# A change to a kernel

A Trainium2 kernel in Tile for eight cores. Each change is traced through the code before it is run; then its result is given, and at the end why.

## The inputs

From the reference program:

~~~python
kernel_name = 'mk_prb_d1_jaxref_r4_b65854'
~~~

The reference program's inputs, by name, type and shape, before any split over the cores:

~~~text
L0_attn_x: bfloat16 [2, 2048, 512]
L0_attn_in_proj_w: bfloat16 [2048, 512]
L0_attn_conv_w: bfloat16 [1024, 4]
L0_attn_conv_b: bfloat16 [1024]
L0_attn_x_proj_w: bfloat16 [1296, 1024]
L0_attn_dt_proj_w: bfloat16 [16, 16]
L0_attn_dt_proj_b: bfloat16 [16]
L0_attn_A_log: bfloat16 [16]
L0_attn_D: bfloat16 [16]
L0_attn_out_proj_w: bfloat16 [512, 1024]
L0_ffn_w1: bfloat16 [1408, 512]
L0_ffn_w2: bfloat16 [1408, 512]
L0_ffn_w3: bfloat16 [512, 1408]
~~~

## The kernel

This version passes the check below.

~~~python
import numpy as np
import ml_dtypes
from concourse import mybir
import concourse.bass as bass
BF = mybir.dt.bfloat16
F32 = mybir.dt.float32
AF = mybir.ActivationFunctionType
OP = mybir.AluOpType
PS = bass.MemoryType.PSUM
AX = mybir.AxisListType
def input_shard_spec():
    eight = (("core_a", "core_b", "hbm"), None)
    return {
        "L0_attn_in_proj_w": eight,
        "L0_ffn_w1": eight,
        "L0_ffn_w2": eight,
        "L0_ffn_w3": eight,
        "L0_attn_out_proj_w": eight,
    }
def _consts():
    bf = ml_dtypes.bfloat16
    k = np.arange(128)
    tri = (k[:, None] <= k[None, :]).astype(np.float32)
    cbf = np.concatenate([np.eye(128, dtype=np.float32), tri], axis=1).astype(bf)
    col = np.arange(2048) // 128
    r = np.arange(64)
    ind = np.where(((r % 32)[:, None] == col[None, :]) & (r % 32 < 16)[:, None], -1.0, 0.0).astype(bf)
    lsel = np.zeros((8, 512), np.float32)
    for e in range(2):
        for c in range(4):
            lsel[e * 4 + c, c * 128:(c + 1) * 128] = 1.0
    pc = np.zeros((8, 8), np.float32)
    for rank in range(8):
        q = rank % 4
        pc[rank, 0] = 1.0 if q > 0 else 0.0
        for j in range(3):
            pc[rank, 1 + j] = 0.0 if j < q else -30000.0
        pc[rank, 4] = 1.0 if q > 1 else 0.0
        pc[rank, 5] = 1.0 if q > 2 else 0.0
    return tri, cbf, ind, lsel.astype(bf), pc
def kernel(tc, ins, outs):
    nc = tc.nc
    out = outs[0].rearrange("b s d -> (b s) d")
    x = ins["L0_attn_x"].rearrange("b s d -> (b s) d")
    win, wxp = ins["L0_attn_in_proj_w"], ins["L0_attn_x_proj_w"]
    tri_d, cbf_d, ind_d, lsel_d, pc_d = (nc.inline_tensor(a, name=n) for a, n in zip(
        _consts(), ("k_tri", "k_cbf", "k_ind", "k_lsel", "k_pc")))
    stg = nc.dram_tensor("stg", [8, 128, 1056], BF)
    cst_d = nc.dram_tensor("cst_d", [2, 16, 512], BF)
    V, A, G, T, S = nc.vector, nc.scalar, nc.gpsimd, nc.tensor, nc.sync
    def heads(ap, n=8):
        return ap.rearrange("p (h q) -> p h q", h=n)
    def over(ap, n=8):
        return ap.unsqueeze(2).to_broadcast([128, n, 64])
    with (
        tc.tile_pool(name="P", bufs=1) as P,
        tc.tile_pool(name="W", bufs=2) as W,
        tc.tile_pool(name="mm", bufs=5, space=PS) as MM,
        tc.tile_pool(name="sm", bufs=3, space=PS) as SM,
    ):
        e_win = [P.tile([128, 8, 512], BF, name=f"e_win{i}", tag=f"t_win{i}") for i in range(2)]
        e_wx = P.tile([128, 8, 1024], BF, name="e_wx", tag="t_wx")
        e_wbc = P.tile([128, 8, 256], BF, name="e_wbc", tag="t_m3")
        e_w12 = P.tile([128, 8, 1408], BF, name="e_w12")
        e_w3o = P.tile([128, 8, 1216], BF, name="e_w3o")
        e_gam = P.tile([128, 8, 4], F32, name="e_gam")
        outg = nc.dram_tensor("outg", [4, 8, 128, 512], BF)
        shared = [e_win[0][:], e_win[1][:], e_wx[:], e_wbc[:], e_w12[:], e_w3o[:], e_gam[:], stg[:], outg[:]]
        with (
            tc.collective(replica_groups=[list(range(8))], shared_outs=shared, sems=12) as cc,
            tc.manual_schedule(engines={mybir.EngineType.PE, mybir.EngineType.Activation, mybir.EngineType.DVE,
                                        mybir.EngineType.Pool}),
        ):
            sems = list(cc.sems)
            def bcast(dst, src, acq=None, pat="R p f -> S p R f"):
                s = sems.pop(0)
                inc = cc.remote_dma_broadcast_einops(dst, src, remote_sem=s, repeat=pat)
                cc.wait_inc(s, inc, acquire=[dst if acq is None else acq])
            A.preload_act_table_set("natural_log_exp_and_others")
            pid = S.partition_id()
            natw = P.tile([128, 2, 512], BF, name="natw", tag="t_xd0")
            cbf = P.tile([128, 256], BF, name="cbf")
            ident, trib = cbf[:, 0:128], cbf[:, 128:256]
            A.dma_start(out=cbf[:], in_=cbf_d[:, :])
            A.dma_start(out=natw[:], in_=win.rearrange("(i p) d -> p i d", p=128))
            nat12 = P.tile([88, 4, 512], BF, name="nat12", tag="t_m0")
            nat3 = P.tile([64, 1408], BF, name="nat3")
            nato = P.tile([64, 1024], BF, name="nato")
            xt = P.tile([128, 5, 512], BF, name="xt")
            V.memset(xt[:, 4, :], 0.0)
            xr = x[bass.ds(pid * 512, 512), :].rearrange("(t p) d -> p t d", p=128)
            pcb = P.tile([128, 8], F32, name="pcb")
            cwr = P.tile([8, 5, 128], BF, name="cwr")
            natx = P.tile([128, 1024], BF, name="natx", tag="t_f0")
            natbc = P.tile([32, 1024], BF, name="natbc", tag="t_f2")
            wdt = P.tile([16, 1024], BF, name="wdt")
            dtwT = P.tile([16, 16], BF, name="dtwT")
            rows = P.tile([128, 48], BF, name="rows")
            S.dma_start(out=xt[0:3, 4, :], in_=x[bass.ds((pid * 512 + 4093) % 4096, 3), :])
            S.dma_start(out=xt[:, 0:2, :], in_=xr[:, 0:2])
            S.dma_start(out=xt[:, 2:4, :], in_=xr[:, 2:4])
            S.dma_start(out=cwr[:, 0:4, :].rearrange("m a b -> m (a b)"),
                        in_=ins["L0_attn_conv_w"].rearrange("(m p) k -> m (p k)", p=128))
            S.dma_start(out=cwr[:, 4, :], in_=ins["L0_attn_conv_b"][:].rearrange("(m p) -> m p", p=128))
            S.dma_start(out=pcb[:], in_=pc_d[bass.ds(pid, 1), :].to_broadcast([128, 8]))
            A.dma_start(out=nat12[:, 0:2, :], in_=ins["L0_ffn_w1"].rearrange("(b p) d -> p b d", p=88))
            A.dma_start(out=nat12[:, 2:4, :], in_=ins["L0_ffn_w2"].rearrange("(b p) d -> p b d", p=88))
            def late_loads(gate):
                A.copy(nat3[0:1, 0:1], gate)
                S.dma_start(out=nat3[:], in_=ins["L0_ffn_w3"][:, :])
                S.dma_start(out=natbc[:], in_=wxp[bass.ds(pid * 32 + 1040, 32), :])
                S.dma_start(out=natx[:], in_=wxp[bass.ds(pid * 128, 128), :])
                with nc.allow_non_contiguous_dma(reason="small weights"):
                    S.dma_start(out=wdt[:], in_=wxp[1024:1040, :])
                    S.dma_start(out=dtwT[:], in_=ins["L0_attn_dt_proj_w"].rearrange("h r -> r h"))
                for i, nm in enumerate(("L0_attn_dt_proj_b", "L0_attn_A_log", "L0_attn_D")):
                    S.dma_start(out=rows[:, i * 16:(i + 1) * 16], in_=ins[nm][:].partition_broadcast(128))
                S.dma_start(out=nato[:], in_=ins["L0_attn_out_proj_w"][:, :])
                S.dma_start(out=tri[:], in_=tri_d[:, :])
                S.dma_start(out=rx[0:64, :], in_=ind_d[:, :])
                S.dma_start(out=lx[64:72, :], in_=lsel_d[:, :])
            tri = P.tile([128, 128], F32, name="tri")
            ones = P.tile([128, 128], F32, name="ones")
            V.memset(ones[:], 1.0)
            rx = P.tile([72, 2048], BF, name="rx")
            lx = P.tile([72, 512], BF, name="lx")
            V.memset(lx[:], 0.0)
            gs = P.tile([128, 4], F32, name="gs")
            V.memset(gs[:], 0.0)
            junk = P.tile([88, 1408], BF, name="junk", tag="t_xd2")
            for i in range(2):
                pt = SM.tile([128, 512], BF, name="pt", tag="s")
                for kt in range(4):
                    T.transpose(pt[:, kt * 128:(kt + 1) * 128], natw[:, i, kt * 128:(kt + 1) * 128], ident)
                mw = P.tile([128, 512], BF, name=f"mw{i}")
                A.copy(mw[:], pt[:])
                if i == 0:
                    late_loads(mw[0:1, 0:1])
                bcast(e_win[i][:], mw[:])
            pcw = SM.tile([128, 5, 8], BF, name="pcw", tag="s")
            for k in range(5):
                src = cwr[:, 0:4, :].rearrange("m a b -> m (a b)").rearrange("m (p k) -> m k p", k=4)[:, k] if k < 4 \
                    else cwr[:, 4, :]
                T.transpose(pcw[:, k, :], src, ident[0:8, 0:8])
            cw = P.tile([128, 5, 8], F32, name="cw")
            st = P.tile([128, 5, 6], F32, name="st")
            mv = P.tile([128, 5, 2], F32, name="mv")
            rstd = P.tile([128, 5], F32, name="rstd")
            xn = P.tile([128, 5, 512], BF, name="xn", tag="t_m2")
            xT = P.tile([128, 4, 512], BF, name="xT")
            xTh = P.tile([128, 4, 4], BF, name="xTh")
            def xnorm(t):
                V.tensor_scalar(xn[:, t, :], xt[:, t, :], mv[:, t, 0:1], rstd[:, t:t + 1], OP.subtract, OP.mult)
            def xtrans(hf):
                pt = SM.tile([128, 4, 256], BF, name="pt", tag="s")
                for t in range(2):
                    for kt in range(4):
                        T.transpose(pt[:, kt, t * 128:(t + 1) * 128],
                                    xn[:, hf * 2 + t, kt * 128:(kt + 1) * 128], ident)
                return pt
            def gpart(i):
                if i < 2:
                    A.activation(junk[:, 0:1024].rearrange("p (a b) -> p a b", a=2), nat12[:, 2 * i:2 * i + 2, :],
                                 AF.Abs, accum_out=gs[0:88, i:i + 1])
                else:
                    A.activation(junk[0:64, :], nat3[:], AF.Abs, accum_out=gs[0:64, 2:3])
            V.bn_stats(out=st[:, 4, :], in_=xt[:, 4, :])
            for t in range(4):
                V.bn_stats(out=st[:, t, :], in_=xt[:, t, :])
            for t in range(5):
                V.bn_aggr(out=mv[:, t, :], in_=st[:, t, :])
            V.tensor_scalar(rstd[:], mv[:, :, 1], 1e-5, None, OP.add)
            gpart(0)
            A.activation(rstd[:], rstd[:], AF.Ln)
            A.activation(rstd[:], rstd[:], AF.Exp, scale=-0.5)
            gpart(1)
            A.preload_act_table_set("silu_and_others")
            V.tensor_copy(cw[:], pcw[:])
            xnorm(0)
            xnorm(1)
            p0 = xtrans(0)
            xnorm(2)
            xnorm(3)
            V.tensor_copy(xT[:, :, 0:256], p0[:])
            p1 = xtrans(1)
            V.tensor_copy(xT[:, :, 256:512], p1[:])
            V.tensor_scalar(rstd[:, 4:5], rstd[:, 4:5], pcb[:, 0:1], None, OP.mult)
            xnorm(4)
            pt = SM.tile([128, 4, 4], BF, name="pt", tag="s")
            for kt in range(4):
                T.transpose(pt[:, kt, :], xn[0:4, 4, kt * 128:(kt + 1) * 128], ident[0:4, 0:4])
            V.tensor_copy(xTh[:], pt[:])
            rowf = P.tile([128, 48], F32, name="rowf")
            def wi(z, m, kt):
                return e_win[m % 2][:, z * 4 + m // 2, kt * 128:(kt + 1) * 128]
            xb = P.tile([128, 8, 520], BF, name="xb", tag="t_m1")
            xbr = P.tile([128, 8, 512], BF, name="xbr", tag="t_xbr")
            sz = P.tile([128, 8, 512], BF, name="sz")
            dtW = P.tile([128, 8, 16], BF, name="dtW")
            mwx = P.tile([128, 8, 128], BF, name="mwx", tag="t_f1")
            mwbc = P.tile([128, 32, 8], BF, name="mwbc")
            conv = []
            def halo(par):
                ph = SM.tile([128, 4, 4], F32, name="ph", tag="s")
                for i in range(4):
                    for kt in range(4):
                        T.matmul(ph[:, i, :], lhsT=wi(0, 2 * i + par, kt), rhs=xTh[:, kt, :], start=kt == 0, stop=kt == 3)
                V.tensor_copy(xb[:, par:8:2, 1:4], ph[:, :, 0:3])
            def in_x(m):
                pm = MM.tile([128, 512], F32, name="pm", tag="m")
                for kt in range(4):
                    T.matmul(pm[:], lhsT=wi(0, m, kt), rhs=xT[:, kt, :], start=kt == 0, stop=kt == 3)
                A.copy(xb[:, m, 4:516], pm[:])
                if m < 2:
                    halo(m)
                t3 = W.tile([128, 512], BF, name="t3", tag="b1k", bufs=8)
                G.tensor_scalar(t3[:], xb[:, m, 4:516], cw[:, 3, m:m + 1], cw[:, 4, m:m + 1], OP.mult, OP.add)
                tk = []
                for k in range(3):
                    t_ = W.tile([128, 512], BF, name=f"t{k}", tag="b1k", bufs=8)
                    V.tensor_scalar(t_[:], xb[:, m, 1 + k:513 + k], cw[:, k, m:m + 1], None, OP.mult)
                    tk.append(t_)
                V.tensor_tensor(tk[0][:], tk[0][:], tk[1][:], OP.add)
                V.tensor_tensor(tk[2][:], tk[2][:], t3[:], OP.add)
                V.tensor_tensor(tk[0][:], tk[0][:], tk[2][:], OP.add)
                conv.append((m, tk[0]))
            def silu_x():
                m, t_ = conv.pop(0)
                A.activation(xbr[:, m, :], t_[:], AF.Silu)
            def in_z(m):
                pm = MM.tile([128, 512], F32, name="pm", tag="m")
                for kt in range(4):
                    T.matmul(pm[:], lhsT=wi(1, m, kt), rhs=xT[:, kt, :], start=kt == 0, stop=kt == 3)
                A.activation(sz[:, m, :], pm[:], AF.Silu)
            in_x(0)
            in_x(2)
            silu_x()
            in_x(4)
            silu_x()
            in_x(6)
            silu_x()
            pt = SM.tile([128, 8, 32], BF, name="pt", tag="s")
            for kt in range(8):
                T.transpose(pt[:, kt, :], natbc[:, kt * 128:(kt + 1) * 128], ident[0:32, 0:32])
            A.copy(mwbc[:].rearrange("p i k -> p k i"), pt[:])
            bcast(e_wbc[:], mwbc[:].rearrange("p a b -> p (a b)"))
            in_x(1)
            silu_x()
            pt = SM.tile([128, 8, 128], BF, name="pt", tag="s")
            for kt in range(8):
                T.transpose(pt[:, kt, :], natx[:, kt * 128:(kt + 1) * 128], ident)
            A.copy(mwx[:], pt[:])
            bcast(e_wx[:], mwx[:].rearrange("p a b -> p (a b)"))
            in_x(3)
            silu_x()
            in_x(5)
            silu_x()
            in_x(7)
            silu_x()
            in_z(0)
            gpart(2)
            bcast(e_gam[:], gs[:])
            in_z(2)
            silu_x()
            in_z(4)
            in_z(6)
            in_z(1)
            pw = SM.tile([128, 8, 16], F32, name="pw", tag="s")
            for kt in range(8):
                T.matmul(pw[:, kt, :], lhsT=wdt[:, kt * 128:(kt + 1) * 128], rhs=dtwT[:], start=True, stop=True)
            V.tensor_copy(dtW[:], pw[:])
            V.tensor_copy(rowf[:], rows[:])
            in_z(3)
            in_z(5)
            in_z(7)
            gsum = P.tile([128, 4], F32, name="gsum")
            thr = P.tile([128, 4], F32, name="thr")
            nthr = P.tile([128, 4], F32, name="nthr")
            qt = P.tile([88, 3456], BF, name="qt", tag="t_win1")
            q12 = qt[:, 0:2048].rearrange("p (a b) -> p a b", a=4)
            q3 = qt[0:64, 2048:3456]
            Drow = P.tile([128, 1024], BF, name="Drow")
            def quant():
                V.tensor_reduce(gsum[:], e_gam[:].rearrange("p r k -> p k r"), AX.X, OP.add)
                pg = SM.tile([128, 4], F32, name="pg", tag="s")
                T.matmul(pg[:], lhsT=ones[:], rhs=gsum[:], start=True, stop=True)
                V.tensor_scalar(thr[:], pg[:], 1.0 / 720896.0, 1e-8, OP.mult, OP.add)
                V.tensor_scalar(nthr[:], thr[:], -0.5, None, OP.mult)
                V.tensor_scalar(thr[:], thr[:], 0.5, None, OP.mult)
                for i in range(2):
                    G.tensor_scalar(q12[:, 2 * i:2 * i + 2, :], nat12[:, 2 * i:2 * i + 2, :], thr[0:88, i:i + 1], None,
                                    OP.is_gt)
                G.tensor_copy(heads(Drow[:], 16), over(rowf[:, 32:48], 16))
                G.tensor_scalar(q3, nat3[:], thr[0:64, 2:3], None, OP.is_gt)
            def quant12():
                for i in range(2):
                    V.scalar_tensor_tensor(q12[:, 2 * i:2 * i + 2, :], nat12[:, 2 * i:2 * i + 2, :], nthr[0:88, i:i + 1],
                                           q12[:, 2 * i:2 * i + 2, :], OP.is_lt, OP.subtract)
                mw12 = P.tile([128, 16, 4, 2, 11], BF, name="mw12", tag="t_m3")
                for hf in range(2):
                    pt = SM.tile([128, 2, 352], BF, name="pt", tag="s")
                    for k in range(2):
                        kt = hf * 2 + k
                        for a in range(4):
                            T.transpose(pt[:, k, a * 88:(a + 1) * 88], q12[:, a, kt * 128:(kt + 1) * 128],
                                        ident[0:88, 0:88])
                        V.tensor_scalar(mw12[:, :, kt].rearrange("p i w j -> p w i j"),
                                        pt[:, k, :].rearrange("p (w i j) -> p w i j", w=2, i=16), -1.0, None, OP.mult)
                bcast(e_w12[:], mw12[:].rearrange("p a b c d -> p (a b c d)"))
            def quant3():
                V.scalar_tensor_tensor(q3, nat3[:], nthr[0:64, 2:3], q3, OP.is_lt, OP.subtract)
                mw3o = P.tile([128, 19, 64], BF, name="mw3o", tag="t_m1")
                q3v = q3.rearrange("p (h j) -> p j h", j=11)
                pt = SM.tile([128, 8, 64], BF, name="pt", tag="s")
                for j in range(8):
                    T.transpose(pt[:, j, :], nato[:, j * 128:(j + 1) * 128], ident[0:64, 0:64])
                A.copy(mw3o[:, 11:19, :], pt[:])
                pt = SM.tile([128, 11, 64], BF, name="pt", tag="s")
                for j in range(11):
                    T.transpose(pt[:, j, :], q3v[:, j], ident[0:64, 0:64])
                V.tensor_scalar(mw3o[:, 0:11, :], pt[:], -0.5, None, OP.mult)
                bcast(e_w3o[:], mw3o[:].rearrange("p a b -> p (a b)"))
            wxv = e_wx[:].rearrange("p r (k c) -> p r k c", k=8)
            wbcv = e_wbc[:].rearrange("p r (i k) -> p (r i) k", k=8)
            kord = (0, 2, 4, 6, 1, 3, 5, 7)
            pd = SM.tile([128, 4, 16], F32, name="pd", tag="s")
            for t in range(4):
                for kt in kord:
                    T.matmul(pd[:, t, :], lhsT=xbr[:, kt, t * 128:(t + 1) * 128], rhs=dtW[:, kt, :],
                             start=kt == 0, stop=kt == 7)
            v = P.tile([128, 4, 16], F32, name="v")
            V.tensor_tensor(v[:], pd[:], rowf[:, 0:16].unsqueeze(1).to_broadcast([128, 4, 16]), OP.add)
            av = P.tile([128, 4, 16], F32, name="av")
            nA = P.tile([128, 16], F32, name="nA")
            A.preload_act_table_set("natural_log_exp_and_others")
            A.activation(nA[:], rowf[:, 16:32], AF.Exp)
            A.activation(av[:], v[:], AF.Abs)
            A.activation(av[:], av[:], AF.Exp, scale=-1.0)
            A.activation(av[:], av[:], AF.Ln, bias=1.0)
            dt = P.tile([128, 4, 16], F32, name="dt")
            V.scalar_tensor_tensor(dt[:], v[:], 0.0, av[:], OP.max, OP.add)
            a_ = P.tile([128, 4, 16], F32, name="a_")
            V.scalar_tensor_tensor(a_[:], dt[:], -1.0, nA[:].unsqueeze(1).to_broadcast([128, 4, 16]), OP.mult, OP.mult)
            bc = []
            for i in range(2):
                pm = MM.tile([128, 512], F32, name="pm", tag="m")
                for kt in kord:
                    T.matmul(pm[:], lhsT=wbcv[:, i * 128:(i + 1) * 128, kt], rhs=xbr[:, kt, :],
                             start=kt == 0, stop=kt == 7)
                t_ = P.tile([128, 512], BF, name=f"bc{i}")
                A.copy(t_[:], pm[:])
                bc.append(t_)
            BT, CT = bc
            Xdt, Xw, DX, F, M = [], [], [], [None], []
            def x_proj(t):
                xd = P.tile([128, 1024], BF, name=f"xd{t}", tag=f"t_xd{t}")
                xw = P.tile([128, 1024], BF, name=f"xw{t}", tag=f"t_xw{t}")
                dx = P.tile([128, 1024], BF, name=f"dx{t}")
                for g in range(2):
                    gs_ = slice(g * 512, (g + 1) * 512)
                    pm = MM.tile([128, 512], F32, name="pm", tag="m")
                    for kt in range(8):
                        T.matmul(pm[:], lhsT=xbr[:, kt, t * 128:(t + 1) * 128], rhs=wxv[:, 4 * g:4 * g + 4, kt, :],
                                 start=kt == 0, stop=kt == 7)
                    xp = W.tile([128, 512], BF, name="xp", tag="b1k", bufs=8)
                    A.copy(xp[:], pm[:])
                    hs = slice(t * 16 + 8 * g, t * 16 + 8 * g + 8)
                    V.tensor_tensor(heads(xw[:, gs_]), heads(pm[:]), over(wdt_[:, hs]), OP.mult)
                    V.tensor_tensor(heads(xd[:, gs_]), heads(pm[:]), over(dt[:, t, 8 * g:8 * g + 8]), OP.mult)
                    G.tensor_tensor(dx[:, gs_], xp[:], Drow[:, gs_], OP.mult)
                Xdt.append(xd)
                Xw.append(xw)
                DX.append(dx)
            def state(c):
                dst = msg[:, 0:1024] if c == 3 else P.tile([128, 1024], BF, name=f"F{c + 1}", tag=f"t_f{c}")[:]
                for g in range(2):
                    gs_ = slice(g * 512, (g + 1) * 512)
                    pm = MM.tile([128, 512], F32, name="pm", tag="m")
                    T.matmul(pm[:], lhsT=Btok[:, c, :], rhs=Xw[c][:, gs_], start=True, stop=True)
                    if c == 0:
                        A.copy(dst[:, gs_], pm[:])
                    else:
                        tmp = W.tile([128, 512], F32, name="ftmp", tag="f2k", bufs=6)
                        G.tensor_tensor(heads(tmp[:]), heads(F[c][:, gs_]), over(dch[:, c, 8 * g:8 * g + 8]), OP.mult)
                        V.tensor_tensor(dst[:, gs_], tmp[:], pm[:], OP.add)
                F.append(dst)
            def scores(i):
                c, g = divmod(i, 4)
                if g == 0:
                    M.append(P.tile([128, 2048], BF, name=f"M{c}", tag=f"t_m{(0, 2, 3, 1)[c]}"))
                gs_ = slice(g * 512, (g + 1) * 512)
                pm = MM.tile([128, 512], F32, name="pm", tag="m")
                T.matmul(pm[:], lhsT=lx[:, c * 128:(c + 1) * 128], rhs=rx[:, gs_], start=True, stop=True)
                r_ = W.tile([128, 512], F32, name="r_", tag="f2k", bufs=6)
                A.activation(r_[:], pm[:], AF.Relu, scale=-1.0)
                l_ = W.tile([128, 512], BF, name="l_", tag="b1k", bufs=8)
                A.activation(l_[:], r_[:], AF.Exp, scale=-1.0)
                V.tensor_tensor(heads(M[c][:, gs_], 4), heads(l_[:], 4),
                                Gm[:, c, :].unsqueeze(1).to_broadcast([128, 4, 128]), OP.mult)
            hid = P.tile([128, 11, 512], BF, name="hid", tag="t_wx")
            w12v = e_w12[:].rearrange("p r (i k w j) -> p (r i) k w j", k=4, w=2, j=11)
            def ffn(j):
                p1 = MM.tile([128, 512], F32, name="pm", tag="m")
                p2 = MM.tile([128, 512], F32, name="pm", tag="m")
                for w_, p_ in ((0, p1), (1, p2)):
                    for kt in range(4):
                        T.matmul(p_[:], lhsT=w12v[:, :, kt, w_, j], rhs=xT[:, kt, :], start=kt == 0, stop=kt == 3)
                th = W.tile([128, 512], BF, name="th", tag="b1k", bufs=8)
                A.activation(th[:], p1[:], AF.Tanh, scale=0.5)
                V.scalar_tensor_tensor(hid[:, j, :], th[:], 1.0, p2[:], OP.add, OP.mult)
            quant()
            pcs = SM.tile([128, 2, 64], F32, name="pcs", tag="s")
            af = a_[:].rearrange("p c h -> p (c h)")
            T.matmul(pcs[:, 0, :], lhsT=tri[:], rhs=af, start=True, stop=True)
            T.matmul(pcs[:, 1, :], lhsT=ones[:], rhs=af, start=True, stop=True)
            pct = SM.tile([16, 512], F32, name="pct", tag="s")
            for c in range(4):
                T.matmul(pct[:, c * 128:(c + 1) * 128], lhsT=a_[:, c, :], rhs=tri[:], start=True, stop=True)
            cs = P.tile([128, 2, 64], F32, name="cs")
            V.tensor_copy(cs[:], pcs[:])
            V.tensor_copy(lx[0:16, :], pct[:])
            V.tensor_tensor(lx[32:48, :], pct[:], lx[0:16, :], OP.subtract)
            S.dma_start(out=cst_d[0], in_=lx[0:16, :])
            S.dma_start(out=cst_d[1], in_=lx[32:48, :])
            for e in range(2):
                S.dma_start(out=rx[64 + 4 * e:68 + 4 * e, :].rearrange("c (h l) -> c h l", h=16),
                            in_=cst_d[e].rearrange("h (c l) -> c h l", c=4))
            wdec = P.tile([128, 64], F32, name="wdec")
            V.tensor_tensor(wdec[:], cs[:, 1, :], cs[:, 0, :], OP.subtract)
            A.activation(wdec[:], wdec[:], AF.Exp)
            wdt_ = P.tile([128, 64], F32, name="wdt_")
            V.tensor_tensor(wdt_[:], wdec[:], dt[:].rearrange("p c h -> p (c h)"), OP.mult)
            dch = P.tile([128, 4, 16], F32, name="dch")
            A.activation(dch[:].rearrange("p c h -> p (c h)"), cs[:, 1, :], AF.Exp)
            ecs = P.tile([128, 64], F32, name="ecs")
            A.activation(ecs[:], cs[:, 0, :], AF.Exp)
            msg = P.tile([128, 1056], BF, name="msg")
            V.tensor_reduce(msg[:, 1024:1056].bitcast(F32), cs[:, 1, :].rearrange("p (c h) -> p h c", c=4), AX.X, OP.add)
            pch = P.tile([128, 4, 16], F32, name="pch")
            V.tensor_copy(pch[:, 1, :], cs[:, 1, 0:16])
            for c in range(2, 4):
                V.tensor_tensor(pch[:, c, :], pch[:, c - 1, :], cs[:, 1, (c - 1) * 16:c * 16], OP.add)
            A.activation(pch[:, 1:4, :], pch[:, 1:4, :], AF.Exp)
            Btok = P.tile([128, 4, 128], BF, name="Btok")
            pt = SM.tile([128, 4, 128], BF, name="pt", tag="s")
            for c in range(4):
                T.transpose(pt[:, c, :], BT[:, c * 128:(c + 1) * 128], ident)
            A.copy(Btok[:], pt[:])
            Gm = P.tile([128, 4, 128], BF, name="Gm")
            x_proj(0)
            pgm = SM.tile([128, 4, 128], F32, name="pgm", tag="s")
            for c in range(4):
                cs_ = slice(c * 128, (c + 1) * 128)
                T.matmul(pgm[:, c, :], lhsT=BT[:, cs_], rhs=CT[:, cs_], start=True, stop=True)
            V.tensor_tensor(Gm[:], pgm[:], trib.unsqueeze(1).to_broadcast([128, 4, 128]), OP.mult)
            quant12()
            x_proj(1)
            state(0)
            quant3()
            scores(0)
            scores(1)
            x_proj(2)
            state(1)
            for i in range(2, 5):
                scores(i)
            x_proj(3)
            state(2)
            for i in range(5, 7):
                scores(i)
            ffn(0)
            state(3)
            bcast(stg[:], msg[:], pat="R p f -> S R p f")
            for j in range(1, 6):
                ffn(j)
                scores(6 + j)
            sin = P.tile([128, 3, 1056], BF, name="sin")
            S.dma_start(out=sin[:], in_=stg[bass.ds((pid // 4) * 4, 3), :, :].rearrange("r p f -> p r f"))
            Tj = [sin[:, j, 1024:1056].bitcast(F32) for j in range(3)]
            ew = P.tile([128, 3, 16], F32, name="ew")
            V.tensor_scalar(ew[:, 0, :], Tj[1], pcb[:, 4:5], pcb[:, 1:2], OP.mult, OP.add)
            V.scalar_tensor_tensor(ew[:, 0, :], Tj[2], pcb[:, 5:6], ew[:, 0, :], OP.mult, OP.add)
            V.tensor_scalar(ew[:, 1, :], Tj[2], pcb[:, 5:6], pcb[:, 2:3], OP.mult, OP.add)
            V.tensor_scalar(ew[:, 2, :], Tj[2], 0.0, pcb[:, 3:4], OP.mult, OP.add)
            A.activation(ew[:], ew[:], AF.Exp)
            Sc = [P.tile([128, 1024], BF, name=f"S{c}", tag=f"t_xw{c}") for c in range(4)]
            def carry0(g):
                gs_ = slice(g * 512, (g + 1) * 512)
                tj = []
                for j in range(3):
                    t_ = W.tile([128, 512], F32, name="t0", tag="f2k", bufs=6)
                    (G if j == 1 else V).tensor_tensor(heads(t_[:]), heads(sin[:, j, gs_]),
                                                       over(ew[:, j, 8 * g:8 * g + 8]), OP.mult)
                    tj.append(t_)
                V.tensor_tensor(tj[0][:], tj[0][:], tj[2][:], OP.add)
                V.tensor_tensor(Sc[0][:, gs_], tj[0][:], tj[1][:], OP.add)
            def carry(c, g):
                gs_ = slice(g * 512, (g + 1) * 512)
                E = V if g == 0 else G
                t_ = W.tile([128, 512], F32, name="t0", tag="f2k", bufs=6)
                E.tensor_tensor(heads(t_[:]), heads(Sc[0][:, gs_]), over(pch[:, c, 8 * g:8 * g + 8]), OP.mult)
                E.tensor_tensor(Sc[c][:, gs_], t_[:], F[c][:, gs_], OP.add)
            Yg = P.tile([128, 8, 512], BF, name="Yg", tag="t_xbr")
            w3v = e_w3o[:].rearrange("p r (j i) -> p j r i", j=19)
            outv = out.rearrange("(r t p) d -> t r p d", t=4, p=128)
            YX = []
            YXall = P.tile([128, 4, 1024], BF, name="yx", tag="t_win0")
            def y_off(c):
                yx = YXall[:, c, :]
                for g in range(2):
                    gs_ = slice(g * 512, (g + 1) * 512)
                    po = MM.tile([128, 512], F32, name="pm", tag="m")
                    T.matmul(po[:], lhsT=CT[:, c * 128:(c + 1) * 128], rhs=Sc[c][:, gs_], start=True, stop=True)
                    yt = W.tile([128, 512], BF, name="yt", tag="b1k", bufs=8)
                    V.tensor_tensor(heads(yt[:]), heads(po[:]), over(ecs[:, c * 16 + 8 * g:c * 16 + 8 * g + 8]), OP.mult)
                    G.tensor_tensor(yx[:, gs_], yt[:], DX[c][:, gs_], OP.add)
                YX.append(yx)
            def y_all(c):
                cs_ = slice(c * 128, (c + 1) * 128)
                for hf in range(2):
                    py = MM.tile([128, 4, 128], F32, name="py", tag="m")
                    for jj in range(4):
                        j = 4 * hf + jj
                        T.matmul(py[:, jj, :], lhsT=YX[c][:, j * 128:(j + 1) * 128], rhs=ident, start=True, stop=False,
                                 skip_group_check=True)
                        for h2 in range(2):
                            h = 2 * j + h2
                            T.matmul(py[64 * h2:64 * h2 + 64, jj, :], lhsT=Xdt[c][:, h * 64:(h + 1) * 64],
                                     rhs=M[c][:, h * 128:(h + 1) * 128], start=False, stop=True, skip_group_check=True)
                    V.tensor_tensor(Yg[:, 4 * hf:4 * hf + 4, cs_], py[:], sz[:, 4 * hf:4 * hf + 4, cs_], OP.mult)
            PO = []
            def ffn_down(t):
                po = MM.tile([128, 512], F32, name="pm", tag="m")
                for j in range(11):
                    T.matmul(po[:], lhsT=hid[:, j, t * 128:(t + 1) * 128], rhs=w3v[:, j], start=j == 0, stop=False)
                PO.append(po)
            def o_proj(t):
                po = PO[t]
                for j in range(8):
                    T.matmul(po[:], lhsT=Yg[:, j, t * 128:(t + 1) * 128], rhs=w3v[:, 11 + j], start=False, stop=j == 7)
                o_ = W.tile([128, 512], BF, name="o_", tag="b1k", bufs=8)
                V.tensor_tensor(o_[:], po[:], xt[:, t, :], OP.add)
                bcast(outg[t], o_[:], pat="R p f -> S R p f")
                S.dma_start(out=outv[t], in_=outg[t])
            carry0(0)
            carry0(1)
            ffn(6)
            scores(12)
            for c in range(1, 4):
                carry(c, 0)
                carry(c, 1)
                ffn(6 + c)
                scores(12 + c)
            y_off(0)
            ffn(10)
            y_off(1)
            ffn_down(0)
            y_all(0)
            ffn_down(1)
            y_off(2)
            y_all(1)
            o_proj(0)
            ffn_down(2)
            y_off(3)
            y_all(2)
            o_proj(1)
            ffn_down(3)
            y_all(3)
            o_proj(2)
            o_proj(3)
~~~

## The check

Each version is built for the chip and then run in the instruction-level simulator with its race detector on. The run must end, and the outputs must be finite and agree with the reference within bounds. A version can fail by a data race, a semaphore race, a deadlock, NaN or inf, wrong values, a read of memory that it has not written, or a refusal by the build. The simulator fills memory that was never written with NaN and refuses most reads of bytes that still belong to an earlier tile. Tile gives a tile its slot at its first write; tiles of one tag take their slots in the order in which the code first writes them, while other ready work may be reordered; a deadlock over slots is found when the kernel is built. The race detector takes semaphore waits and drains, with what follows from them, as order. Queue order serves between TensorE's matmuls and transposes, except in the row-tile case below; on another engine it does not order a compute instruction's write after an earlier compute instruction's read, whatever the distance. It also counts as data races, when nothing orders them, two engines on one PSUM bank and 32-partition quadrant, reads included; two matmuls from different row tiles of one tiling mode into one bank and quadrant; and two Pool instructions in which different Q7 cores both read or both write the same 16 partitions, the cores being counted from each operand's start partition. A wait on an engine's compute instruction covers its earlier compute instructions. Most reads of SBUF or PSUM bytes last written under another tensor's name are refused, padding included.

## Change 1, to the kernel above

~~~diff
--- before.py
+++ after.py
@@ -2,6 +2,8 @@
 import ml_dtypes
 from concourse import mybir
 import concourse.bass as bass
+from concourse.kernels.custom_comms.operand import get_peer_info
+from concourse.libnrt import ArmIdentity
 BF = mybir.dt.bfloat16
 F32 = mybir.dt.float32
 AF = mybir.ActivationFunctionType
@@ -69,7 +71,7 @@
         with (
             tc.collective(replica_groups=[list(range(8))], shared_outs=shared, sems=12) as cc,
             tc.manual_schedule(engines={mybir.EngineType.PE, mybir.EngineType.Activation, mybir.EngineType.DVE,
-                                        mybir.EngineType.Pool}),
+                                        mybir.EngineType.Pool, mybir.EngineType.SP}),
         ):
             sems = list(cc.sems)
             def bcast(dst, src, acq=None, pat="R p f -> S p R f"):
@@ -96,15 +98,15 @@
             wdt = P.tile([16, 1024], BF, name="wdt")
             dtwT = P.tile([16, 16], BF, name="dtwT")
             rows = P.tile([128, 48], BF, name="rows")
-            S.dma_start(out=xt[0:3, 4, :], in_=x[bass.ds((pid * 512 + 4093) % 4096, 3), :])
             S.dma_start(out=xt[:, 0:2, :], in_=xr[:, 0:2])
             S.dma_start(out=xt[:, 2:4, :], in_=xr[:, 2:4])
+            S.dma_start(out=xt[0:3, 4, :], in_=x[bass.ds((pid * 512 + 4093) % 4096, 3), :])
             S.dma_start(out=cwr[:, 0:4, :].rearrange("m a b -> m (a b)"),
                         in_=ins["L0_attn_conv_w"].rearrange("(m p) k -> m (p k)", p=128))
             S.dma_start(out=cwr[:, 4, :], in_=ins["L0_attn_conv_b"][:].rearrange("(m p) -> m p", p=128))
             S.dma_start(out=pcb[:], in_=pc_d[bass.ds(pid, 1), :].to_broadcast([128, 8]))
-            A.dma_start(out=nat12[:, 0:2, :], in_=ins["L0_ffn_w1"].rearrange("(b p) d -> p b d", p=88))
-            A.dma_start(out=nat12[:, 2:4, :], in_=ins["L0_ffn_w2"].rearrange("(b p) d -> p b d", p=88))
+            S.dma_start(out=nat12[:, 0:2, :], in_=ins["L0_ffn_w1"].rearrange("(b p) d -> p b d", p=88))
+            S.dma_start(out=nat12[:, 2:4, :], in_=ins["L0_ffn_w2"].rearrange("(b p) d -> p b d", p=88))
             def late_loads(gate):
                 A.copy(nat3[0:1, 0:1], gate)
                 S.dma_start(out=nat3[:], in_=ins["L0_ffn_w3"][:, :])
@@ -164,8 +166,7 @@
                                  AF.Abs, accum_out=gs[0:88, i:i + 1])
                 else:
                     A.activation(junk[0:64, :], nat3[:], AF.Abs, accum_out=gs[0:64, 2:3])
-            V.bn_stats(out=st[:, 4, :], in_=xt[:, 4, :])
-            for t in range(4):
+            for t in range(5):
                 V.bn_stats(out=st[:, t, :], in_=xt[:, t, :])
             for t in range(5):
                 V.bn_aggr(out=mv[:, t, :], in_=st[:, t, :])
@@ -184,12 +185,6 @@
             V.tensor_copy(xT[:, :, 0:256], p0[:])
             p1 = xtrans(1)
             V.tensor_copy(xT[:, :, 256:512], p1[:])
-            V.tensor_scalar(rstd[:, 4:5], rstd[:, 4:5], pcb[:, 0:1], None, OP.mult)
-            xnorm(4)
-            pt = SM.tile([128, 4, 4], BF, name="pt", tag="s")
-            for kt in range(4):
-                T.transpose(pt[:, kt, :], xn[0:4, 4, kt * 128:(kt + 1) * 128], ident[0:4, 0:4])
-            V.tensor_copy(xTh[:], pt[:])
             rowf = P.tile([128, 48], F32, name="rowf")
             def wi(z, m, kt):
                 return e_win[m % 2][:, z * 4 + m // 2, kt * 128:(kt + 1) * 128]
@@ -200,6 +195,13 @@
             mwx = P.tile([128, 8, 128], BF, name="mwx", tag="t_f1")
             mwbc = P.tile([128, 32, 8], BF, name="mwbc")
             conv = []
+            def halo_x():
+                V.tensor_scalar(rstd[:, 4:5], rstd[:, 4:5], pcb[:, 0:1], None, OP.mult)
+                xnorm(4)
+                pt = SM.tile([128, 4, 4], BF, name="pt", tag="s")
+                for kt in range(4):
+                    T.transpose(pt[:, kt, :], xn[0:4, 4, kt * 128:(kt + 1) * 128], ident[0:4, 0:4])
+                V.tensor_copy(xTh[:], pt[:])
             def halo(par):
                 ph = SM.tile([128, 4, 4], F32, name="ph", tag="s")
                 for i in range(4):
@@ -211,6 +213,8 @@
                 for kt in range(4):
                     T.matmul(pm[:], lhsT=wi(0, m, kt), rhs=xT[:, kt, :], start=kt == 0, stop=kt == 3)
                 A.copy(xb[:, m, 4:516], pm[:])
+                if m == 0:
+                    halo_x()
                 if m < 2:
                     halo(m)
                 t3 = W.tile([128, 512], BF, name="t3", tag="b1k", bufs=8)
@@ -232,8 +236,17 @@
                 for kt in range(4):
                     T.matmul(pm[:], lhsT=wi(1, m, kt), rhs=xT[:, kt, :], start=kt == 0, stop=kt == 3)
                 A.activation(sz[:, m, :], pm[:], AF.Silu)
+            gsum = P.tile([128, 4], F32, name="gsum")
+            thr = P.tile([128, 4], F32, name="thr")
+            nthr = P.tile([128, 4], F32, name="nthr")
+            qt = P.tile([88, 3456], BF, name="qt", tag="t_sin")
+            q12 = qt[:, 0:2048].rearrange("p (a b) -> p a b", a=4)
+            q3 = qt[0:64, 2048:3456]
+            Drow = P.tile([128, 1024], BF, name="Drow")
             in_x(0)
             in_x(2)
+            gpart(2)
+            bcast(e_gam[:], gs[:])
             silu_x()
             in_x(4)
             silu_x()
@@ -253,13 +266,21 @@
             bcast(e_wx[:], mwx[:].rearrange("p a b -> p (a b)"))
             in_x(3)
             silu_x()
+            V.tensor_reduce(gsum[:], e_gam[:].rearrange("p r k -> p k r"), AX.X, OP.add)
+            pg = SM.tile([128, 4], F32, name="pg", tag="s")
+            T.matmul(pg[:], lhsT=ones[:], rhs=gsum[:], start=True, stop=True)
+            V.tensor_scalar(thr[:], pg[:], 1.0 / 720896.0, 1e-8, OP.mult, OP.add)
+            V.tensor_scalar(nthr[:], thr[:], -0.5, None, OP.mult)
+            V.tensor_scalar(thr[:], thr[:], 0.5, None, OP.mult)
             in_x(5)
             silu_x()
             in_x(7)
             silu_x()
+            for i in range(2):
+                G.tensor_scalar(q12[:, 2 * i:2 * i + 2, :], nat12[:, 2 * i:2 * i + 2, :], thr[0:88, i:i + 1], None,
+                                OP.is_gt)
+            G.tensor_scalar(q3, nat3[:], thr[0:64, 2:3], None, OP.is_gt)
             in_z(0)
-            gpart(2)
-            bcast(e_gam[:], gs[:])
             in_z(2)
             silu_x()
             in_z(4)
@@ -270,28 +291,10 @@
                 T.matmul(pw[:, kt, :], lhsT=wdt[:, kt * 128:(kt + 1) * 128], rhs=dtwT[:], start=True, stop=True)
             V.tensor_copy(dtW[:], pw[:])
             V.tensor_copy(rowf[:], rows[:])
+            G.tensor_copy(heads(Drow[:], 16), over(rowf[:, 32:48], 16))
             in_z(3)
             in_z(5)
             in_z(7)
-            gsum = P.tile([128, 4], F32, name="gsum")
-            thr = P.tile([128, 4], F32, name="thr")
-            nthr = P.tile([128, 4], F32, name="nthr")
-            qt = P.tile([88, 3456], BF, name="qt", tag="t_win1")
-            q12 = qt[:, 0:2048].rearrange("p (a b) -> p a b", a=4)
-            q3 = qt[0:64, 2048:3456]
-            Drow = P.tile([128, 1024], BF, name="Drow")
-            def quant():
-                V.tensor_reduce(gsum[:], e_gam[:].rearrange("p r k -> p k r"), AX.X, OP.add)
-                pg = SM.tile([128, 4], F32, name="pg", tag="s")
-                T.matmul(pg[:], lhsT=ones[:], rhs=gsum[:], start=True, stop=True)
-                V.tensor_scalar(thr[:], pg[:], 1.0 / 720896.0, 1e-8, OP.mult, OP.add)
-                V.tensor_scalar(nthr[:], thr[:], -0.5, None, OP.mult)
-                V.tensor_scalar(thr[:], thr[:], 0.5, None, OP.mult)
-                for i in range(2):
-                    G.tensor_scalar(q12[:, 2 * i:2 * i + 2, :], nat12[:, 2 * i:2 * i + 2, :], thr[0:88, i:i + 1], None,
-                                    OP.is_gt)
-                G.tensor_copy(heads(Drow[:], 16), over(rowf[:, 32:48], 16))
-                G.tensor_scalar(q3, nat3[:], thr[0:64, 2:3], None, OP.is_gt)
             def quant12():
                 for i in range(2):
                     V.scalar_tensor_tensor(q12[:, 2 * i:2 * i + 2, :], nat12[:, 2 * i:2 * i + 2, :], nthr[0:88, i:i + 1],
@@ -408,7 +411,6 @@
                 th = W.tile([128, 512], BF, name="th", tag="b1k", bufs=8)
                 A.activation(th[:], p1[:], AF.Tanh, scale=0.5)
                 V.scalar_tensor_tensor(hid[:, j, :], th[:], 1.0, p2[:], OP.add, OP.mult)
-            quant()
             pcs = SM.tile([128, 2, 64], F32, name="pcs", tag="s")
             af = a_[:].rearrange("p c h -> p (c h)")
             T.matmul(pcs[:, 0, :], lhsT=tri[:], rhs=af, start=True, stop=True)
@@ -447,13 +449,13 @@
                 T.transpose(pt[:, c, :], BT[:, c * 128:(c + 1) * 128], ident)
             A.copy(Btok[:], pt[:])
             Gm = P.tile([128, 4, 128], BF, name="Gm")
+            quant12()
             x_proj(0)
             pgm = SM.tile([128, 4, 128], F32, name="pgm", tag="s")
             for c in range(4):
                 cs_ = slice(c * 128, (c + 1) * 128)
                 T.matmul(pgm[:, c, :], lhsT=BT[:, cs_], rhs=CT[:, cs_], start=True, stop=True)
             V.tensor_tensor(Gm[:], pgm[:], trib.unsqueeze(1).to_broadcast([128, 4, 128]), OP.mult)
-            quant12()
             x_proj(1)
             state(0)
             quant3()
@@ -473,7 +475,7 @@
             for j in range(1, 6):
                 ffn(j)
                 scores(6 + j)
-            sin = P.tile([128, 3, 1056], BF, name="sin")
+            sin = P.tile([128, 3, 1056], BF, name="sin", tag="t_sin")
             S.dma_start(out=sin[:], in_=stg[bass.ds((pid // 4) * 4, 3), :, :].rearrange("r p f -> p r f"))
             Tj = [sin[:, j, 1024:1056].bitcast(F32) for j in range(3)]
             ew = P.tile([128, 3, 16], F32, name="ew")
@@ -528,6 +530,7 @@
                                      rhs=M[c][:, h * 128:(h + 1) * 128], start=False, stop=True, skip_group_check=True)
                     V.tensor_tensor(Yg[:, 4 * hf:4 * hf + 4, cs_], py[:], sz[:, 4 * hf:4 * hf + 4, cs_], OP.mult)
             PO = []
+            PAS = {a.logical: a.pa for a in (ArmIdentity(k, n=128) for k in range(128))}
             def ffn_down(t):
                 po = MM.tile([128, 512], F32, name="pm", tag="m")
                 for j in range(11):
@@ -539,8 +542,18 @@
                     T.matmul(po[:], lhsT=Yg[:, j, t * 128:(t + 1) * 128], rhs=w3v[:, 11 + j], start=False, stop=j == 7)
                 o_ = W.tile([128, 512], BF, name="o_", tag="b1k", bufs=8)
                 V.tensor_tensor(o_[:], po[:], xt[:, t, :], OP.add)
-                bcast(outg[t], o_[:], pat="R p f -> S R p f")
-                S.dma_start(out=outv[t], in_=outg[t])
+                S.dma_start(out=outv[t, 0], in_=o_[:])
+                recv = sems.pop(0)
+                for arm in tc.SwitchCoreId([mybir.EngineType.Pool], n=128):
+                    rank, base = arm.logical % 8, arm.logical - arm.logical % 8
+                    if rank:
+                        to = get_peer_info(arm.pa, PAS[base])
+                        cc.remote_dma(outg[t, rank], o_[:], remote_sem=recv, pid=to.peer_pid, routing_id=to.peer_routing_id,
+                                      dma_engine_mask=to.peer_dma_mask)
+                    else:
+                        inc = sum(get_peer_info(PAS[base + r], arm.pa).peer_dma_mask.bit_count() for r in range(1, 8))
+                        cc.wait_inc(recv, inc, acquire=[outg[t]])
+                S.dma_start(out=outv[t, 1:8], in_=outg[t, 1:8])
             carry0(0)
             carry0(1)
             ffn(6)
~~~

### Trace

1. Hunks in order.
- Two imports are added: `get_peer_info` and `ArmIdentity`.
- `EngineType.SP` joins the manual schedule, so SP keeps the written order.
- The halo load of `xt[0:3, 4, :]` goes after the two main loads, and the `nat12` loads move from `A` to `S`.
- `bn_stats` runs t=0..4 in one loop.
- The halo normalisation becomes `halo_x()`, called in `in_x(0)`; it uses SM tag "s", `xn`, `xTh`, `rstd[:,4]`.
- `qt` changes tag from `t_win1` to `t_sin`, and `sin` takes `t_sin`.
- `gpart(2)` and the `e_gam` broadcast go after `in_x(2)`. The threshold goes after `in_x(3)`, the Pool compares after `in_x(7)`, and the `Drow` copy after `rowf`. `quant()` disappears.
- `quant12()` goes before `x_proj(0)`.
- The output broadcast becomes a gather: seven ranks write rank 0's `outg[t, rank]` under `recv`.

2. Does a fixed SP order create a wait cycle? SP issues xt, cwr, pcb and nat12, none of which needs a computed value except `xt[0:3,4]`, which follows `V.memset(xt[:, 4, :], 0.0)`. `late_loads` then waits for `A.copy(nat3[0:1, 0:1], gate)`. That needs `mw0`, whose inputs `natw` and `cbf` are on the ACT queue. Next come the `cst_d` stores (after the `lx` copies), the `rx` loads, `sin` and the output. Each wait points to earlier program text, so the order gives no cycle.

3. `xt[:,4]`: the memset still precedes the DMA in the code, and `bn_stats` at t=4 still follows both. Rows 3..127 are zeros and rows 0..2 are loaded. `bn_aggr` comes after all five. Nothing is read unwritten.

4. Does `halo(0)` read `xTh` before its write? In `in_x(0)` the lines are `if m == 0: halo_x()` and then `if m < 2: halo(m)`. `halo_x` scales `rstd[:,4:5]` by `pcb`, writes `xn[:,4]`, transposes 4 rows four times into [128,4,4] bf16, and copies to `xTh`. `halo(0)` follows, and `halo(1)` in `in_x(1)` much later. Columns 1:4 of the even `xb` blocks are written before the convolution of m=0. The SM ring of three banks sees p0, p1, pt, ph, and ph takes the slot of p0, which was copied out long before. The suspicion is closed by the call order.

5. `t_sin`: `qt` takes 3456·2 = 6912 bytes and `sin` 3·1056·2 = 6336. `qt` is first written by the Pool `is_gt` after `in_x(7)`. Its last reads are the `q3v` transposes in `quant3()`, before `scores(0)`. `sin` is first written after `scores(11)` by a DMA that fills all of its 128×3168 elements. The DMA waits for the release, which lies earlier in every queue. No slot cycle arises, and no byte of `sin` is read unwritten.

6. Space: tag `t_win1` stays 8192 for `e_win[1]`; growth is 6912−6336 = 576. Totals in bytes:
- Tags `t_win0/1` 16384, `t_wx` 16384, `t_m3` 4096, `e_w12` 22528, `e_w3o` 19456, `e_gam` 128: 78976.
- natw 2048, cbf 512, nat12 4096, nat3 2816, nato 2048, xt 5120, pcb 32, cwr 1280, natx and natbc 4096, wdt 2048, dtwT and rows 128: 103200.
- tri and ones 1024, rx 4096, lx 1024, gs 16, junk 2816, mw 2048, cw/st/mv/rstd 340, `t_m2` 5120, xT and xTh 4128: 123812.
- rowf 192, xb 8320, xbr and sz 16384, dtW 256, mwx 2048, mwbc 512, gsum/thr/nthr 48, qt 6912, Drow 2048: 160532.
- v to a_ 1088, bc 2048, xd1 and xd3 4096, xw and dx 16384, cs to pch 3904, Btok and Gm 2048, ew 192: 190292.
- W: 8·1024 + 6·2048 = 20480. Total 210772, and about 210880 with 32-byte rounding.

The Trainium skill's SBUF page gives about 208 KiB usable, or 212992. It fits by about 2 KiB.

7. Threshold: `gpart(2)` reads `nat3` after its load and writes `gs[0:64, 2:3]`; columns 0 and 1 come from earlier `gpart` calls, and `gs` was memset. The broadcast sends all of `gs`. `V.tensor_reduce(gsum[:], e_gam[:]...` follows the acquiring wait. Every rank sends before it waits, so peers cannot block one another here. `pg` goes to SM, and `thr` is scaled by 1/720896 and then by 0.5, as before.

8. Are the Pool operands ready? `q12` reads `nat12` and `thr` (in SBUF), and the Pool touches no PSUM. `q3` covers rows 0:64. All operands start at partition 0, so each Q7 core keeps its own partitions. `Drow` reads `rowf` after `V.tensor_copy(rowf[:], rows[:])` and is first used in `x_proj(0)`. `quant12` writes `mw12` in `t_m3` after the `wbcv` matmuls, the last readers of `e_wbc`; `M2` comes later. The order of first writes is e_wbc, mw12, M2 on both sides.

9. Semaphores: pops are win0, win1, gam, wbc, wx, w12, w3o, stg = 8, plus four `recv` = 12, matching `sems=12`. Every `recv` is fresh for its t, so no other traffic can meet its wait.

10. The gather at t=0: rank 3 runs `cc.remote_dma(outg[t, rank], o_[:], ...)` into rank 0's `outg[0,3]`. Rank 0 waits for the sum of seven mask bit counts with `acquire=[outg[t]]`, then SP copies `outg[0,1:8]` into `outv[0,1:8]`, [7,128,512] on both sides. `outv[0,0]` comes from the local `o_`. Rows (r,t,p) match rank·512 + t·128 + p. t=3 is the same with the last semaphore. That the increment per transfer equals the mask's bit count lies in library lines not printed; the same function with the same (sender, receiver) pair gives both mask and count.

11. Does the Pool wait on rank 0 block its peers? Between `o_proj(0)` and `o_proj(1)` rank 0's Pool still owes the adds of `y_off(3)`. No peer's send at t=0 needs anything from rank 0 after `stg`. All seven arrive, and Pool goes on. `o_` has two readers, the SP store and the remote DMA; its b1k ring has 8 slots and four `o_` tiles.

12. Ranks 1 to 7: who writes their `outg`? Nobody does, since every `to` is `PAS[base]`. Yet `S.dma_start(out=outv[t, 1:8], in_=outg[t, 1:8])` runs on all ranks, and their `outv[t,0]` gets their own shard. Their copy of `out` is therefore mostly never-written bytes. Rank 0's copy is complete and right. Whether the check compares each core's `out` or takes one replica is not printed, nor whether a plain DRAM-to-DRAM move of unwritten bytes is refused.

13. Weighing: steps 2 to 11 leave no race, cycle, bad index or overflow. The riskiest new access is the read of `outg[t, 1:8]`. On rank 0 it is closed by `cc.wait_inc(recv, inc, acquire=[outg[t]])`; on the others it moves unwritten data into a replica that no computation uses. The design plainly delivers the result on rank 0 only. The forecast is a narrow pass, on the reading that rank 0's output is the one compared; otherwise the unwritten `outg` on ranks 1 to 7 fails first.

Verdict before the run: it passes the check (chance of passing: 56 in 100).

### Result

The version produced NaN or inf.

~~~text
concourse.bass_interp.WorkerFailure: Worker process crashed during simulation: 2 (exit code 1), 3 (exit code 1), 4 (exit code 1), 5 (exit code 1), 6 (exit code 1), 7 (exit code 1), 8 (exit code 1)
Worker 2 raised bass_rust.NonfiniteError: outg has 458752 nan elements, 100%
(The other workers' errors are in this exception's `raised`, and on stderr.)
~~~

## Trying a fix

Step 12 found it: 458752 = 7·128·512 is the unwritten `outg[t, 1:8]` that the unconditional SP copy reads on ranks 1 to 7, likely workers 2 to 8. Only the receiving arm may copy; placed there on Pool, the switch's engine, it waits for that arm's `recv` count.

~~~diff
--- before.py
+++ after.py
@@ -554,5 +554,5 @@
                         inc = sum(get_peer_info(PAS[base + r], arm.pa).peer_dma_mask.bit_count() for r in range(1, 8))
                         cc.wait_inc(recv, inc, acquire=[outg[t]])
-                S.dma_start(out=outv[t, 1:8], in_=outg[t, 1:8])
+                        G.dma_start(out=outv[t, 1:8], in_=outg[t, 1:8])
             carry0(0)
             carry0(1)
~~~

No sender reads its own `outg` any more, and the receiver reads it after seven arrivals. Rank 0's Pool now waits at each gather, but its remaining adds feed no peer's send, so no cycle arises. On-chip space and the twelve semaphores are unchanged. The main risk is a comparison of every core's output, since ranks 1 to 7 still leave most rows unwritten; a smaller one is a local DMA inside a Pool arm. Chance of passing: 62 in 100.

The patched version passed the check.

The run confirms that the check accepts rank 0's gathered output with ranks 1 to 7 leaving `outv[t, 1:8]` unwritten; the patched version was not run on a chip. The patch cures the fault, since seven cores no longer make the read. It gives up an overlap: rank 0's Pool now waits in `o_proj(0)` before the adds of `y_off(3)`. Filling `outg[t]` on every core by the old broadcast would also do, but would undo the gather.

## Why change 1 failed

The stated check decides: memory never written is NaN, and a plain DMA copy that reads it as bf16 fails. An acquire orders later accesses but brings no data: the join pads the other arms' count, and no byte arrives in their `outg`. Before the change, `bcast(outg[t], o_[:], ...)` filled the whole buffer on every core, so the unconditional copy of that version was safe.

On a chip those seven copies would move stale bytes into replicas no computation uses, while rank 0's output is complete, so only the checker objects.

The trace in hindsight. Step 12 found the lines ("Nobody does, since every `to` is `PAS[base]`") and then left open "whether a plain DRAM-to-DRAM move of unwritten bytes is refused". The check's text settles that. Step 13 then called it a move into "a replica that no computation uses" and ranked a certain event on seven cores below a pass. The passing run bears out that the unwritten replicas are accepted, but the read itself is caught.

Step 11 rests on a false premise, "the Pool wait on rank 0": in the failing version `cc.wait_inc` executes nothing and holds no engine, and later accesses to `outg[t]` wait. Its conclusion of no blocking stands. In the patched version the copy is issued from Pool, so there Pool does wait, and the same argument, that no peer's send needs that engine, then carries weight. The total of step 6 (210772) and the twelve semaphores of step 9 recount correctly.

To carry over. When a broadcast to all cores becomes a gather to one, check every later read of the receiving buffer that still runs on all cores: on each other core, name who writes those bytes.
